# A change to a kernel

A Trainium2 kernel in raw Bass. Each change is traced through the code before it is run; then its result is given, and at the end why.

## The inputs

The reference program's inputs, by name, type and shape:

~~~text
L0_attn_x: float32 [32, 256, 128]
L0_attn_w_in: float32 [384, 128]
L0_attn_b_in: float32 [384]
L0_attn_w_out: float32 [128, 128]
L0_attn_b_out: float32 [128]
L0_ffn_router_w: float32 [64, 128]
L0_ffn_e_bias: float32 [64]
L0_ffn_Wg: float32 [64, 128, 64]
L0_ffn_Wu: float32 [64, 128, 64]
L0_ffn_Wd: float32 [64, 64, 128]
L0_ffn_SWg: float32 [128, 128]
L0_ffn_SWu: float32 [128, 128]
L0_ffn_SWd: float32 [128, 128]
L1_attn_Wq: float32 [4, 128, 128]
L1_attn_bq: float32 [4, 128]
L1_attn_Wk: float32 [4, 128, 128]
L1_attn_bk: float32 [4, 128]
L1_attn_Wv: float32 [4, 128, 128]
L1_attn_bv: float32 [4, 128]
L1_attn_Wo: float32 [4, 128, 128]
L1_attn_bo: float32 [4, 128]
L1_attn_u_bias: float32 [4, 16, 8]
L1_attn_W1: float32 [4, 512, 128]
L1_attn_b1: float32 [4, 512]
L1_attn_W2: float32 [4, 128, 512]
L1_attn_b2: float32 [4, 128]
L1_attn_ln1_w: float32 [4, 128]
L1_attn_ln1_b: float32 [4, 128]
L1_attn_ln2_w: float32 [4, 128]
L1_attn_ln2_b: float32 [4, 128]
L1_ffn_gate_w: float32 [8, 128]
L1_ffn_expert_w: float32 [8, 128, 128]
L1_ffn_expert_b: float32 [8, 128]
L1_ffn_combine_w: float32 [128, 128]
L2_attn_wq: float32 [128, 16, 8]
L2_attn_wk: float32 [128, 16, 8]
L2_attn_wv: float32 [128, 16, 8]
L2_attn_wo: float32 [128, 128]
L2_attn_omega: float32 [32, 8]
L2_attn_ln1_g: float32 [128]
L2_attn_ln1_b: float32 [128]
L2_attn_w1: float32 [128, 512]
L2_attn_b1: float32 [512]
L2_attn_w2: float32 [512, 128]
L2_attn_b2: float32 [128]
L2_attn_ln2_g: float32 [128]
L2_attn_ln2_b: float32 [128]
L2_ffn_w_gate: float32 [352, 128]
L2_ffn_w_up: float32 [352, 128]
L2_ffn_w_down: float32 [128, 352]
L3_attn_W: float32 [128, 384]
L3_attn_b: float32 [384]
L3_ffn_base_W: float32 [128, 128]
L3_ffn_base_b: float32 [128]
L3_ffn_disc_mu: float32 [8, 128]
L3_ffn_disc_sigma: float32 [8, 128]
L3_ffn_down_W: float32 [8, 128, 64]
L3_ffn_down_b: float32 [8, 64]
L3_ffn_up_W: float32 [8, 64, 128]
L3_ffn_up_b: float32 [8, 128]
L3_ffn_conv_W: float32 [8, 128, 128]
L3_ffn_conv_b: float32 [8, 128]
~~~

## The kernel

This version passes the check below. Parts that the changes do not touch are left out, as marked.

~~~python
import math
import concourse.bass as bass
from concourse import mybir
from contextlib import ExitStack
F32, BF16, I32 = mybir.dt.float32, mybir.dt.bfloat16, mybir.dt.int32
ALU = mybir.AluOpType
ACT = mybir.ActivationFunctionType
AX = mybir.AxisListType
P = 128
D = 128
SEQS, SEQ = 32, 256
TILES = SEQS * SEQ // P
QT = SEQ // P
BLK = 512
BT = BLK // P
BLOCKS = TILES // BT
HEADS, HD = 16, 8
# ... lines 18 to 21 left out
        self.eng = eng
    def link(self, ins):
        self.eng.drain()
def rows(buf, first, count):
    return buf[:, bass.ds(first, count), :]
def ln_stats(v, chain, src, stats, moments, done):
    nt = src.shape[1]
    for t in range(nt):
        ins = v.bn_stats(stats[:, t, :], src[:, t, :])
    chain.link(ins)
    for t in range(nt):
        ins = v.bn_aggr(moments[:, t, :], stats[:, t, :])
    ins.then_inc(done, 1)
def ln_rstd(g, chain, moments, veps, minus_half, rstd, eps, done, apart):
    nt = rstd.shape[1]
    g.sem_inc(apart, 1)
    chain.link(g.tensor_scalar_add(veps[:, 0:nt], moments[:, 0:nt, 1], eps))
    g.tensor_tensor(rstd[:, 0:nt], veps[:, 0:nt], minus_half[:, 0:nt], op=ALU.pow).then_inc(done, 1)
def ln_apply(v, src, moments, rstd, xn):
    for t in range(src.shape[1]):
        ins = v.tensor_scalar(xn[:, t, :], src[:, t, :], moments[:, t, 0:1], rstd[:, t:t + 1],
                              ALU.subtract, ALU.mult)
    return ins
# ... lines 45 to 47 left out
    def sb(self, name, shape, dt=F32):
        return self.stack.enter_context(self.nc.sbuf_tensor(self.tag + name, shape, dt))
    def ps(self, name, shape, dt=F32):
        return self.stack.enter_context(self.nc.psum_tensor(self.tag + name, shape, dt))
    def sem(self, names):
        made = [self.stack.enter_context(self.nc.semaphore(self.tag + n)) for n in names.split()]
        self.sems += made
        return made if len(made) > 1 else made[0]
# ... lines 56 to 59 left out
def rounds(eng, step, count, behind=False):
    step(-1, True, False, False)
    step(0, True, True, False)
    with eng.Fori(0, count - 2) as i:
        step(i + 1, True, True, behind)
    step(count - 1, False, True, behind)
    if behind:
        step(count, False, False, True)
def later(n, least):
    return not isinstance(n, int) or n >= least
# ... lines 70 to 72 left out
        stats = k.sb("stats", [P, BT, 6]); moments = k.sb("moments", [P, BT, 2])
        veps = k.sb("veps", [P, TILES]); mhalf = k.sb("mhalf", [P, TILES])
        setup, veps_done, rstd_done = k.sem("setup veps_done rstd_done")
# ... lines 76 to 81 left out
                g.tensor_tensor(core["rstd"][:, :], veps[:, :], mhalf[:, :], op=ALU.pow).then_inc(rstd_done, 1)
# ... lines 83 to 104 left out
    return v.tensor_tensor(dst, centred, wide("rstd"), op=ALU.mult)
QPART = [0, 1, 2, 0, 1, 0]
KPART = [0, 0, 0, 1, 1, 2]
def attention(nc, core, tag, store, eps, w, rel, layer=None):
# ... lines 109 to 111 left out
    W_IN = 16 * (14 if rel else 8)
    SCALE = float(HD) ** -0.5
    with ExitStack() as held:
        def sb(name, shape, dt=F32):
            return held.enter_context(nc.sbuf_tensor(tag + name, shape, dt))
        def ps(name, shape, dt=F32):
            return held.enter_context(nc.psum_tensor(tag + name, shape, dt))
        sems = []
        def sem(name):
            s = held.enter_context(nc.semaphore(tag + name))
            sems.append(s)
            return s
# ... lines 124 to 126 left out
        mhalf = sb("mhalf", [P, QT])
        maskq = sb("maskq", [P, P], BF16); maskk = sb("maskk", [P, P], BF16)
        esel = sb("esel", [P, HEADS, P], BF16)
        stats = sb("stats", [P, QT, 6]); moments = sb("moments", [P, QT, 2])
        veps = sb("veps", [P, QT]); rstd = sb("rstd", [P, QT])
        xn = sb("xn", [P, QT, D]); xnT = [sb(f"xnT{b}", [P, SEQ]) for b in range(2)]
# ... lines 133 to 144 left out
            lnw = sb("lnw", [P, 2]); u12 = sb("u12", [P, 2 * D])
# ... lines 146 to 157 left out
        AT = dict(T=ring[:, 0:SEQ], C0=bank[0], C1=bank[1], Q=pctx[:, 0:SEQ], K=ring[:, 0:SEQ],
# ... lines 159 to 185 left out
        with nc.Block() as block:
# ... lines 187 to 202 left out
                def step(n, b, half, qk, val, att, outp):
                    if not qk:
                        return
                    m = n + 2
                    sp.wait_ge(parts_done, m + 1)
                    if not isinstance(m, int) or m >= 2:
                        sp.wait_ge(pv_done, (m - 1) * GROUPS)
                    sp.dma_start(scratch[b].rearrange("c s p t -> p (c s) t"),
                                 parts[b][:, :, :, :].rearrange("p c s t -> p (c s) t")).then_inc(wrote[b], 16)
                    sp.wait_ge(wrote[b], (half + 2) * 16)
                    for c in range(6):
                        for comp, dst, part in ((0, sq[b], QPART[c]), (1, sk[b], KPART[c]),
                                                (2, sq[b], QPART[c]))[:NS]:
                            lo = c * HD + (48 if comp == 2 else 0)
                            sp.dma_start(dst[lo:lo + HD, :, :],
                                         scratch[b][comp, part].rearrange("(h r) t -> r h t", r=HD)
                                         ).then_inc(stack[b], 16)
# ... lines 220 to 384 left out
            def _(pe):
# ... lines 386 to 390 left out
                def step(n, b, half, qk, val, att, outp):
# ... lines 392 to 524 left out
                    if val:
                        pe.wait_ge(stack[vb], (half + 1 + b) * 16 * READS)
                        maxima(n + 1, vb, 0)
                    if att:
                        values(3)
                every_round(pe, step)
# ... lines 531 to 537 stand in the diff
        w1 = k.sb("w1", [P, CH * P]); w2 = k.sb("w2", [P, CH, D])
# ... lines 539 to 638 stand in the diff
        k = Held(nc, stack, tag)
        stats = k.sb("stats", [P, BT, 6]); moments = k.sb("moments", [P, BT, 2])
        veps = k.sb("veps", [P, BT]); rstd = k.sb("rstd", [P, BT]); mhalf = k.sb("mhalf", [P, BT])
        xn = k.sb("xn", [P, BT, D]); scaled = k.sb("scaled", [P, BT, D])
        gb = k.sb("gb", [P, 2, D])
        w_in, setup, apart, stats_done, rstd_done = k.sem("w_in setup apart stats_done rstd_done")
        with nc.Block() as block:
            if then == "add":
                @block.sync
                def _(sp):
                    sp.dma_start(gb[:, :, :], w.partition_broadcast(P)).then_inc(w_in, 16)
            @block.gpsimd
            def _(g):
                chain = Chain(g)
                g.memset(mhalf[:, :], -0.5).then_inc(setup, 1)
                g.wait_ge(setup, 1)
                with g.Fori(0, BLOCKS) as n:
                    g.wait_ge(stats_done, n + 1)
# ... lines 657 to 677 left out
def routed_experts(nc, core, tag, w):
    E, GR, EG, TOPK, KG = 64, 8, 8, 8, 4
    CH = E // 2
    OUT_AT, T_AT, LOGIT_AT, COEF_AT = 1, 4, 8, 29
    ROUTE_AT = 11
    with ExitStack() as stack:
# ... lines 684 to 687 left out
        stats = k.sb("stats", [P, BT, 6]); moments = k.sb("moments", [P, BT, 2])
        veps = k.sb("veps", [P, BT]); rstd = k.sb("rstd", [P, BT]); mhalf = k.sb("mhalf", [P, BT])
        xn = k.sb("xn", [P, BT, D]); nextT = k.sb("nextT", [P, BLK]); xnT = k.sb("xnT", [P, BLK])
# ... lines 691 to 695 left out
        rank = k.sb("rank", [P, BT * GR]); gmask = k.sb("gmask", [P, BT * GR])
        masked = k.sb("masked", [P, BT, E]); top = k.sb("top", [P, BT, 8]); left = k.sb("left", [P, BT, E])
        picked = k.sb("picked", [P, BT, E]); wsum = k.sb("wsum", [P, BT]); winv = k.sb("winv", [P, BT])
        coef = k.sb("coef", [P, BT, E]); crest = k.sb("crest", [P, BT, E])
# ... lines 700 to 702 left out
        silu = [k.sb(f"silu{b}", [P, BLK]) for b in range(2)]
        gated = k.sb("gated", [P, BLK]); hidden = [k.sb(f"hidden{b}", [P, BLK]) for b in range(2)]
        oT = k.sb("oT", [P, BLK])
        pG = [k.ps(f"pG{b}", [P, BLK]) for b in range(2)]; pU = [k.ps(f"pU{b}", [P, BLK]) for b in range(2)]
        pC = [k.ps(f"pC{b}", [P, BLK]) for b in range(2)]
        pO = k.ps("pO", [P, BLK]); misc = k.ps("misc", [P, BLK])
# ... lines 709 to 714 left out
        W_IN = 16 * 11
        with nc.Block() as block:
# ... lines 717 to 729 left out
                def step(n, ahead, now, back):
                    if ahead:
                        g.wait_ge(stats_done, n + 2)
                        ln_rstd(g, chain, moments, veps, mhalf, rstd, 1e-5, rstd_done, apart)
                rounds(g, step, BLOCKS, behind=True)
            @block.vector
            def _(v):
                chain = Chain(v)
                v.wait_ge(w_in, W_IN)
                def tt(out, a, b, op):
                    chain.link(v.tensor_tensor(out, a, b, op=op))
                def route(part, m):
# ... lines 742 to 754 left out
                    if part == 2:
# ... lines 756 to 758 left out
                        other = gs[:, :].rearrange("p (t o g) -> p t o g", o=1, g=GR).broadcast_to((P, BT, GR, GR))
# ... lines 760 to 883 left out
            def _(pe):
                pe.wait_ge(w_in, W_IN)
                ident, identb = core["ident"], core["identb"]
# ... lines 887 to 911 left out
                def step(n, ahead, now, back):
# ... lines 913 to 923 left out
                    for c in range(NC if now else 0):
# ... lines 925 to 927 left out
                        if ahead and c == T_AT:
                            if back:
                                pe.wait_ge(r_taken, n)
# ... lines 931 to 949 left out
                        make_T(m)
                        make_logits(m)
                        make_coef(m)
                    if back and not now:
                        make_out(n - 1)
                rounds(pe, step, BLOCKS, behind=True)
# ... lines 956 to 1177 stand in the diff
    HM = HEADS * M
    KS = float(HD) ** -0.25
    LOGM = -0.5 * math.log(M)
    row_moments(nc, core, tag + "m_", core["x"], 1e-5)
    with ExitStack() as stack:
        k = Held(nc, stack, tag)
# ... lines 1184 to 1192 left out
        pT = k.ps("pT", [P, BLK]); pF = [k.ps(f"pF{b}", [P, 2 * HM]) for b in range(2)]; pV = k.ps("pV", [P, BLK])
        pP = k.ps("pP", [P, BLK]); pK = k.ps("pK", [P, BLK])
        pN, pO = pK, pK
        (w_in, setup, wf_pe, wf_done, xn_done, t_pe, xnT_done, f_pe, sq_done,
         arg_done, ex_done, phi_done, v_done, pp_pe, phiT_done, kv_pe, kv_done, n_pe, ctx_done, c_pe, ctxT_done,
         o_pe) = k.sem(
# ... lines 1199 to 1201 left out
        W_IN = 16 * (4 + HEADS)
# ... lines 1203 to 1292 left out
                def step(n, ahead, now, back):
                    m = n + 1
                    if now:
                        act.wait_ge(pp_pe, n * QT + 1)
                        act.activation(phiT[:, 0, :], pP[:, :], ACT.Copy).then_inc(phiT_done, 1)
                    if ahead:
                        act.wait_ge(t_pe, m + 1)
                        act.activation(xnT[:, :], pT[:, 0:SEQ], ACT.Copy).then_inc(xnT_done, 1)
                    if now:
                        act.wait_ge(pp_pe, n * QT + 2)
                        act.activation(phiT[:, 1, :], pP[:, :], ACT.Copy).then_inc(phiT_done, 1)
                    if ahead:
                        lengths(m, 0)
                        exponentials(m, 0)
                        lengths(m, 1)
                    if now:
                        act.wait_ge(c_pe, n + 1)
                        act.activation(ctxT[:, :], pT[:, 0:SEQ], ACT.Copy).then_inc(ctxT_done, 1)
                    if ahead:
                        exponentials(m, 1)
# ... lines 1313 to 1385 left out
    I, B16 = 352, 16
# ... lines 1387 to 1395 left out
        xn = k.sb("xn", [P, BT, D]); xq = k.sb("xq", [P, BT, D]); xqT = k.sb("xqT", [P, BLK])
        amax = k.sb("amax", [P, WIDE // B16]); scl = k.sb("scl", [P, WIDE // B16]); inv = k.sb("inv", [P, WIDE // B16])
        mag = k.sb("mag", [P, WIDE]); low = k.sb("low", [P, WIDE]); high = k.sb("high", [P, WIDE])
        silu = [k.sb(f"silu{b}", [P, I]) for b in range(2)]
# ... lines 1400 to 1402 left out
        pT = k.ps("pT", [P, BLK])
        pG = [k.ps(f"pG{b}", [P, BLK]) for b in range(2)]; pU = [k.ps(f"pU{b}", [P, BLK]) for b in range(2)]
        pH = k.ps("pH", [P, BLK]); pO = k.ps("pO", [P, BLK])
# ... lines 1406 to 1429 left out
                def step(n, b, ahead, now, back):
                    if not ahead:
                        return
                    m, mb = n + 1, 1 - b
                    for t in range(BT):
                        g.wait_ge(silu_done, m * BT + t + 1)
                        if later(m, 2):
                            g.wait_ge(hq_done, m - 1)
                        g.sem_inc(apart, 1)
                        g.tensor_tensor(hid[mb][:, t, :], up[t % 2][:, :], silu[t % 2][:, :], op=ALU.mult
                                        ).then_inc(hid_done, 1)
# ... lines 1441 to 1564 left out
def one_head_attention(nc, core, tag, w):
    SCALE = float(D) ** -0.5
# ... lines 1567 to 1572 left out
        xn = k.sb("xn", [P, QT, D]); xnT = k.sb("xnT", [P, SEQ])
# ... lines 1574 to 1576 left out
        pT = k.ps("pT", [P, BLK]); pQ = k.ps("pQ", [P, BLK]); pK = k.ps("pK", [P, BLK]); pV = k.ps("pV", [P, BLK])
# ... lines 1578 to 1688 left out
def adapters(nc, core, tag, w):
    E, R = 8, 64
    W = R + D + D + 3
    row_moments(nc, core, tag + "m_", core["x"], 1e-5)
    with ExitStack() as stack:
# ... lines 1694 to 1699 left out
        xn = k.sb("xn", [P, QT, D]); xnT = k.sb("xnT", [P, SEQ]); sqr = k.sb("sqr", [P, SEQ])
        sum1 = k.sb("sum1", [P, 1]); sum2 = k.sb("sum2", [P, 1]); mean1 = k.sb("mean1", [P, 1])
        mean2 = k.sb("mean2", [P, 1])
        gain = k.sb("gain", [1, E]); best = k.sb("best", [1, E]); at = k.sb("at", [1, E], mybir.dt.uint32)
# ... lines 1704 to 1706 left out
        pT = k.ps("pT", [P, BLK]); pL = k.ps("pL", [P, BLK]); pB = k.ps("pB", [P, BLK]); pH = k.ps("pH", [P, BLK])
# ... lines 1708 to 1712 left out
        W_IN = 16 * 11
        DOWN, UP, CONV, BD, BU, BC = 0, R, R + D, R + 2 * D, R + 2 * D + 1, R + 2 * D + 2
        with nc.Block() as block:
# ... lines 1716 to 1798 left out
            def _(pe):
                ident = core["ident"]
                pe.wait_ge(w_in, W_IN)
                pe.wait_ge(disc_done, 1)
                def step(n, ahead, now, back):
# ... lines 1804 to 1809 left out
                    if ahead:
# ... lines 1811 to 1813 left out
                        ins.then_inc(t_pe, 1)
# ... lines 1815 to 1818 left out
                    if ahead:
# ... lines 1820 to 1822 left out
                        pe.matmul(pL[0:1, 0:E], onescol[:, :], square[:, :], start=False, stop=True).then_inc(l_pe, 1)
# ... lines 1824 to 1830 left out
                    if now:
                        pe.wait_ge(yT_done, n + 1)
                        if later(n, 1):
                            pe.wait_ge(x_done, n)
                        for t in range(QT):
                            ins = pe.transpose(pR[:, t * P:(t + 1) * P], yT[:, t * P:(t + 1) * P], ident)
# ... lines 1837 to 1853 stand in the diff
    return {n[len(prefix):]: x for n, x in a.items() if n.startswith(prefix)}
def stage_a0(nc, core, a):
    attention(nc, core, "a0_", core["x"], 1e-5, part_of(a, "a0_"), False)
def stage_f0(nc, core, a):
    routed_experts(nc, core, "f0_", part_of(a, "f0_"))
def stage_a1(nc, core, a):
    normalise(nc, core, "i1_", core["x"], 1e-5, "init")
    with nc.Fori(0, 4) as layer:
        attention(nc, core, "a1_", core["h"], 1e-6, part_of(a, "a1_"), True, layer)
        feed_forward(nc, core, "f1_", core["h"], 1e-6, part_of(a, "f1_"), True, layer)
def stage_r1(nc, core, a):
# ... lines 1865 to 1872 stand in the diff
    one_head_attention(nc, core, "a3_", part_of(a, "a3_"))
def stage_f3(nc, core, a):
    adapters(nc, core, "f3_", part_of(a, "f3_"))
def load_core(nc, a, pool):
    core = {}
    x = pool("x_store", [P, TILES, D])
    h = pool("h_store", [P, TILES, D])
    ident = pool("ident", [P, P])
    identb = pool("identb", [P, P], BF16)
    core["mean"], core["rstd"] = pool("row_mean", [P, TILES]), pool("row_rstd", [P, TILES])
    got = nc.alloc_semaphore("core_in")
    with nc.Block() as block:
        @block.sync
        def _(sp):
            sp.dma_start(ident[:, :], a["ident"]).then_inc(got, 16)
            sp.dma_start(identb[:, :], a["identb"]).then_inc(got, 16)
            for c in range(8):
                sp.dma_start(x[:, c * 8:(c + 1) * 8, :],
                             a["x"].rearrange("s (t p) d -> p (s t) d", p=P)[:, c * 8:(c + 1) * 8, :]
                             ).then_inc(got, 16)
            sp.wait_ge(got, 160)
    core.update(x=x, h=h, ident=ident[:, :], identb=identb[:, :])
    for name in ("maskq", "maskk", "esel", "turn", "kturn", "tri", "selhm", "sell", "diag", "iota8"):
        core[name] = a[name]
# ... lines 1897 to 1994 left out
    core = load_core(nc, a, lambda name, shape, dt=F32: nc.alloc_sbuf_tensor(name, shape, dt))
# ... lines 1996 to 2020 left out
~~~

## The check

Each version is built for the chip and then run in the instruction-level simulator with its race detector on. The run must end, and the outputs must be finite and agree with the reference within bounds. A version can fail by a data race, a semaphore race, a deadlock, NaN or inf, wrong values, a read of memory that it has not written, or a refusal by the build. The simulator fills memory that was never written with NaN and refuses most reads of bytes that still belong to an earlier tile.

## Change 1, to the kernel above

~~~diff
--- before.py
+++ after.py
@@ -531,7 +531,7 @@
         for s in sems:
             nc.gpsimd.sem_clear(s)
         nc.all_engine_barrier()
-def feed_forward(nc, core, tag, store, eps, w, add_to_store, layer=None):
+def feed_forward(nc, core, tag, store, eps, w, add_to_store, layer=None, gb=None):
     CH = 4
     with ExitStack() as stack:
         k = Held(nc, stack, tag)
@@ -539,100 +539,145 @@
         lnw = k.sb("lnw", [P, 2]); b1 = k.sb("b1", [P, CH]); b2 = k.sb("b2", [P, 1])
         stats = k.sb("stats", [P, BT, 6]); moments = k.sb("moments", [P, BT, 2])
         veps = k.sb("veps", [P, BT]); rstd = k.sb("rstd", [P, BT]); mhalf = k.sb("mhalf", [P, BT])
-        xn = k.sb("xn", [P, BT, D]); xnT = k.sb("xnT", [P, BLK])
+        xn = k.sb("xn", [P, BT, D]); xnT = [k.sb(f"xnT{b}", [P, BLK]) for b in range(2)]
         act_out = k.sb("act_out", [P, CH, BLK]); oT = k.sb("oT", [P, BLK])
+        if gb is not None:
+            gain = k.sb("gain", [P, 2, D]); out = k.sb("out", [P, BT, D]); scaled = k.sb("scaled", [P, BT, D])
+            stats2 = k.sb("stats2", [P, BT, 6]); moments2 = k.sb("moments2", [P, BT, 2])
+            veps2 = k.sb("veps2", [P, BT]); rstd2 = k.sb("rstd2", [P, BT])
         pT = k.ps("pT", [P, BLK]); pH = [k.ps(f"pH{c}", [P, BLK]) for c in range(CH)]
-        pO = k.ps("pO", [P, BLK]); pR = k.ps("pR", [P, BLK])
+        pO = [k.ps(f"pO{b}", [P, BLK]) for b in range(2)]; pR = k.ps("pR", [P, BLK])
         (w_in, setup, apart, stats_done, rstd_done, xn_done, t_pe, xnT_done, h_pe, gelu_done, o_pe, o_done,
-         r_pe, r_taken) = k.sem("w_in setup apart stats_done rstd_done xn_done t_pe xnT_done h_pe gelu_done "
-                                "o_pe o_done r_pe r_taken")
-        W_IN = 16 * 5
+         r_pe, r_taken, stats2_done, rstd2_done, out_done, affine_done, x_done) = k.sem(
+            "w_in setup apart stats_done rstd_done xn_done t_pe xnT_done h_pe gelu_done "
+            "o_pe o_done r_pe r_taken stats2_done rstd2_done out_done affine_done x_done")
+        W_IN = 16 * (5 if gb is None else 6)
         with nc.Block() as block:
             @block.sync
             def _(sp):
-                for dst, name in ((w1[:, :], "w1"), (w2[:, :, :], "w2"), (lnw[:, :], "ln"), (b1[:, :], "b1"),
+                for dst, name in ((lnw[:, :], "ln"), (w1[:, :], "w1"), (b1[:, :], "b1"), (w2[:, :, :], "w2"),
                                   (b2[:, :], "b2")):
                     sp.dma_start(dst, w[name] if layer is None else w[name][layer]).then_inc(w_in, 16)
+                if gb is not None:
+                    sp.dma_start(gain[:, :, :], gb.partition_broadcast(P)).then_inc(w_in, 16)
             @block.gpsimd
             def _(g):
                 chain = Chain(g)
                 g.memset(mhalf[:, :], -0.5).then_inc(setup, 1)
                 g.wait_ge(setup, 1)
-                def step(n, ahead, now, back):
-                    if ahead:
-                        g.wait_ge(stats_done, n + 2)
+                g.wait_ge(w_in, W_IN)
+                def step(n, b):
+                    if gb is not None and within(n - 1):
+                        g.wait_ge(stats2_done, n)
+                        ln_rstd(g, chain, moments2, veps2, mhalf, rstd2, eps, rstd2_done, apart)
+                    if within(n + 3):
+                        g.wait_ge(stats_done, n + 4)
                         ln_rstd(g, chain, moments, veps, mhalf, rstd, eps, rstd_done, apart)
-                rounds(g, step, BLOCKS)
+                    if gb is not None and within(n - 1):
+                        g.wait_ge(out_done, n)
+                        if later(n, 2):
+                            g.wait_ge(x_done, n - 1)
+                        chain.link(g.tensor_tensor(scaled[:, :, :], out[:, :, :],
+                                                   gain[:, 0:1, :].broadcast_to((P, BT, D)), op=ALU.mult))
+                        g.tensor_tensor(scaled[:, :, :], scaled[:, :, :],
+                                        gain[:, 1:2, :].broadcast_to((P, BT, D)), op=ALU.add).then_inc(affine_done, 1)
+                deep(g, step)
             @block.vector
             def _(v):
                 chain = Chain(v)
-                def step(n, ahead, now, back):
-                    if ahead:
-                        m = n + 1
-                        src = rows(store, m * BT, BT)
-                        v.drain()
-                        ln_stats(v, chain, src, stats, moments, stats_done)
-                        v.wait_ge(rstd_done, m + 1)
-                        if later(m, 1):
-                            v.wait_ge(xnT_done, m)
-                        ln_apply(v, src, moments, rstd, xn).then_inc(xn_done, 1)
-                    if now:
-                        v.wait_ge(r_pe, n + 1)
-                        dst = rows(store, n * BT, BT)
+                def step(n, b):
+                    if within(n + 2):
+                        v.wait_ge(rstd_done, n + 3)
+                        if later(n, -1):
+                            v.wait_ge(t_pe, n + 2)
+                        ln_apply(v, rows(store, (n + 2) * BT, BT), moments, rstd, xn).then_inc(xn_done, 1)
+                    if within(n - 1):
+                        v.wait_ge(r_pe, n)
                         got = pR[:, :].rearrange("p (t d) -> p t d", d=D)
-                        if add_to_store:
-                            v.tensor_tensor(dst, got, dst, op=ALU.add).then_inc(r_taken, 1)
+                        if gb is not None:
+                            ln_stats(v, chain, got, stats2, moments2, stats2_done)
                         else:
-                            v.tensor_copy(dst, got).then_inc(r_taken, 1)
-                rounds(v, step, BLOCKS)
+                            dst = rows(store, (n - 1) * BT, BT)
+                            if add_to_store:
+                                v.tensor_tensor(dst, got, dst, op=ALU.add).then_inc(r_taken, 1)
+                            else:
+                                v.tensor_copy(dst, got).then_inc(r_taken, 1)
+                    v.drain()
+                    if within(n + 3):
+                        ln_stats(v, chain, rows(store, (n + 3) * BT, BT), stats, moments, stats_done)
+                    if gb is not None and within(n - 2):
+                        v.wait_ge(affine_done, n - 1)
+                        dst = rows(core["x"], (n - 2) * BT, BT)
+                        v.tensor_tensor(dst, scaled[:, :, :], dst, op=ALU.add).then_inc(x_done, 1)
+                    if gb is not None and within(n - 1):
+                        v.wait_ge(rstd2_done, n)
+                        if later(n, 2):
+                            v.wait_ge(affine_done, n - 1)
+                        ln_apply(v, got, moments2, rstd2, out).then_inc(r_taken, 1)
+                        v.sem_inc(out_done, 1)
+                deep(v, step)
+                if gb is not None:
+                    v.wait_ge(affine_done, BLOCKS)
+                    dst = rows(core["x"], (BLOCKS - 1) * BT, BT)
+                    v.tensor_tensor(dst, scaled[:, :, :], dst, op=ALU.add)
             @block.scalar
             def _(act):
                 act.wait_ge(w_in, W_IN)
-                def step(n, ahead, now, back):
-                    if now:
-                        for c in range(CH):
-                            act.wait_ge(h_pe, n * CH + c + 1)
+                def step(n, b):
+                    for c in range(CH):
+                        if c == CH - 1:
+                            if within(n + 2):
+                                act.wait_ge(t_pe, n + 3)
+                                act.activation(xnT[b][:, :], pT[:, :], ACT.Identity, bias=lnw[:, 1:2], scale=lnw[:, 0:1]
+                                               ).then_inc(xnT_done, 1)
+                            if within(n):
+                                act.wait_ge(o_pe, n + 1)
+                                if later(n, 1):
+                                    act.wait_ge(r_pe, n)
+                                act.activation(oT[:, :], pO[b][:, :], ACT.Identity, bias=b2[:, 0:1]).then_inc(o_done, 1)
+                        if within(n + 1):
+                            act.wait_ge(h_pe, (n + 1) * CH + c + 1)
                             act.activation(act_out[:, c, :], pH[c][:, :], ACT.Gelu, bias=b1[:, c:c + 1]
                                            ).then_inc(gelu_done, 1)
-                    if ahead:
-                        act.wait_ge(t_pe, n + 2)
-                        act.activation(xnT[:, :], pT[:, :], ACT.Identity, bias=lnw[:, 1:2], scale=lnw[:, 0:1]
-                                       ).then_inc(xnT_done, 1)
-                    if now:
-                        act.wait_ge(o_pe, n + 1)
-                        if later(n, 1):
-                            act.wait_ge(r_pe, n)
-                        act.activation(oT[:, :], pO[:, :], ACT.Identity, bias=b2[:, 0:1]).then_inc(o_done, 1)
-                rounds(act, step, BLOCKS)
+                deep(act, step)
             @block.tensor
             def _(pe):
                 pe.wait_ge(w_in, W_IN)
-                def step(n, ahead, now, back):
-                    if now:
-                        pe.wait_ge(xnT_done, n + 1)
-                        for c in range(CH):
-                            pe.matmul(pH[c][:, :], w1[:, c * P:(c + 1) * P], xnT[:, :], start=True, stop=True
+                ident = core["ident"]
+                def step(n, b):
+                    if not add_to_store and within(n):
+                        if later(n, 2):
+                            pe.wait_ge(o_done, n - 1)
+                        pe.matmul(pO[b][:, :], ident, xnT[b][:, :], start=True, stop=False)
+                    for c in range(CH):
+                        if within(n):
+                            pe.wait_ge(gelu_done, n * CH + c + 1)
+                            if c == 0 and add_to_store and later(n, 2):
+                                pe.wait_ge(o_done, n - 1)
+                            ins = pe.matmul(pO[b][:, :], w2[:, c, :], act_out[:, c, :],
+                                            start=(c == 0 and add_to_store), stop=(c == CH - 1))
+                            if c == CH - 1:
+                                ins.then_inc(o_pe, 1)
+                        if within(n + 1):
+                            if c == 0:
+                                pe.wait_ge(xnT_done, n + 2)
+                            pe.matmul(pH[c][:, :], w1[:, c * P:(c + 1) * P], xnT[1 - b][:, :], start=True, stop=True
                                       ).then_inc(h_pe, 1)
-                        if not add_to_store:
-                            pe.matmul(pO[:, :], core["ident"], xnT[:, :], start=True, stop=False)
-                    if ahead:
-                        pe.wait_ge(xn_done, n + 2)
-                        for t in range(BT):
-                            ins = pe.transpose(pT[:, t * P:(t + 1) * P], xn[:, t, :], core["ident"])
-                        ins.then_inc(t_pe, 1)
-                    if now:
-                        for c in range(CH):
-                            pe.wait_ge(gelu_done, n * CH + c + 1)
-                            ins = pe.matmul(pO[:, :], w2[:, c, :], act_out[:, c, :],
-                                            start=(c == 0 and add_to_store), stop=(c == CH - 1))
-                        ins.then_inc(o_pe, 1)
-                        pe.wait_ge(o_done, n + 1)
-                        if later(n, 1):
-                            pe.wait_ge(r_taken, n)
-                        for t in range(BT):
-                            ins = pe.transpose(pR[:, t * P:(t + 1) * P], oT[:, t * P:(t + 1) * P], core["ident"])
-                        ins.then_inc(r_pe, 1)
-                rounds(pe, step, BLOCKS)
+                        if c == 1 and within(n - 1):
+                            pe.wait_ge(o_done, n)
+                            if later(n, 2):
+                                pe.wait_ge(r_taken, n - 1)
+                            for t in range(BT):
+                                ins = pe.transpose(pR[:, t * P:(t + 1) * P], oT[:, t * P:(t + 1) * P], ident)
+                            ins.then_inc(r_pe, 1)
+                        if c == 2 and within(n + 2):
+                            pe.wait_ge(xn_done, n + 3)
+                            if later(n, -1):
+                                pe.wait_ge(xnT_done, n + 2)
+                            for t in range(BT):
+                                ins = pe.transpose(pT[:, t * P:(t + 1) * P], xn[:, t, :], ident)
+                            ins.then_inc(t_pe, 1)
+                deep(pe, step)
         k.clear()
 def normalise(nc, core, tag, src_store, eps, then, w=None):
     with ExitStack() as stack:
@@ -956,222 +1001,170 @@
         k.clear()
 def top2_experts(nc, core, tag, w):
     E = 8
-    EV = 5
     with ExitStack() as stack:
         k = Held(nc, stack, tag)
         we = k.sb("we", [P, E * D]); wgate = k.sb("wgate", [P, E]); wc = k.sb("wc", [P, D])
-        tri = k.sb("tri", [P, E * E])
-        be = k.sb("be", [3, E * D]); bpart = k.sb("bpart", [3, 3, E * D], BF16); brest = k.sb("brest", [3, E * D])
-        bpick = k.sb("bpick", [3, E * D]); b3 = k.sb("b3", [3, E * D], BF16); ones3 = k.sb("ones3", [3, P], BF16)
+        be = k.sb("be", [P, E * D]); tri = k.sb("tri", [P, E * E])
         stats = k.sb("stats", [P, BT, 6]); moments = k.sb("moments", [P, BT, 2])
         veps = k.sb("veps", [P, BT]); rstd = k.sb("rstd", [P, BT]); mhalf = k.sb("mhalf", [P, BT])
-        xn = k.sb("xn", [P, BT, D]); xnT = [k.sb(f"xnT{b}", [P, BLK]) for b in range(2)]
+        xn = k.sb("xn", [P, BT, D]); xnT = k.sb("xnT", [P, BLK])
         lg = k.sb("lg", [P, BT, E]); mx = k.sb("mx", [P, BT]); ex = k.sb("ex", [P, BT, E])
         sm = k.sb("sm", [P, BT]); inv = k.sb("inv", [P, BT]); pr = k.sb("pr", [P, BT, E])
         more = k.sb("more", [P, BT * E, E]); same = k.sb("same", [P, BT * E, E]); rank = k.sb("rank", [P, BT, E])
-        coef = [k.sb(f"coef{b}", [P, BT, E]) for b in range(2)]
+        coef = k.sb("coef", [P, BT, E])
+        pre = [k.sb(f"pre{b}", [P, E * D]) for b in range(2)]
         silu = [k.sb(f"silu{b}", [P, E, D]) for b in range(2)]
-        part = [k.sb(f"part{b}", [P, E - EV, D]) for b in range(2)]
+        part = [k.sb(f"part{b}", [P, E, D]) for b in range(2)]
         mixed = [k.sb(f"mixed{b}", [P, D]) for b in range(2)]; mixT = k.sb("mixT", [P, D])
-        acc = [k.sb(f"acc{b}", [P, D]) for b in range(2)]
         pT = k.ps("pT", [P, BLK]); pL = k.ps("pL", [P, BLK])
         pE = [k.ps(f"pE{b}", [P, E * D]) for b in range(2)]
         pM = k.ps("pM", [P, BLK]); pO = k.ps("pO", [P, BLK])
-        (w_in, setup, apart, bias_done, stats_done, rstd_done, xn_done, t_pe, xnT_done, logit_pe, max_done, exp_done,
-         coef_done, e_pe, silu_done, part_done, mixed_done, m_pe, mixT_done, o_pe, x_done
-         ) = k.sem("w_in setup apart bias_done stats_done rstd_done xn_done t_pe xnT_done logit_pe max_done exp_done "
-                   "coef_done e_pe silu_done part_done mixed_done m_pe mixT_done o_pe x_done")
+        (w_in, setup, apart, stats_done, rstd_done, xn_done, t_pe, xnT_done, logit_pe, max_done, exp_done,
+         coef_done, e_pe, pre_done, silu_done, part_done, mixed_done, m_pe, mixT_done, o_pe, x_done
+         ) = k.sem("w_in setup apart stats_done rstd_done xn_done t_pe xnT_done logit_pe max_done exp_done "
+                   "coef_done e_pe pre_done silu_done part_done mixed_done m_pe mixT_done o_pe x_done")
         W_IN = 16 * 5
         with nc.Block() as block:
             @block.sync
             def _(sp):
-                for dst, src in ((be, w["be"].partition_broadcast(3)), (wgate, w["gate"]),
-                                 (tri, core["tri"].partition_broadcast(P)), (we, w["we"]), (wc, w["wc"])):
+                for dst, src in ((we, w["we"]), (wgate, w["gate"]), (wc, w["wc"]),
+                                 (be, w["be"].partition_broadcast(P)), (tri, core["tri"].partition_broadcast(P))):
                     sp.dma_start(dst[:, :], src).then_inc(w_in, 16)
             @block.gpsimd
             def _(g):
                 chain = Chain(g)
                 g.memset(mhalf[:, :], -0.5).then_inc(setup, 1)
-                g.memset(ones3[:, :], 1.0).then_inc(setup, 1)
-                g.wait_ge(setup, 2)
-                def step(n, b):
-                    if within(n + 2):
-                        g.wait_ge(stats_done, n + 3)
+                g.wait_ge(setup, 1)
+                def step(n, ahead, now, back):
+                    if ahead:
+                        g.wait_ge(stats_done, n + 2)
                         ln_rstd(g, chain, moments, veps, mhalf, rstd, 1e-5, rstd_done, apart)
-                    if within(n):
-                        g.wait_ge(coef_done, n + 1)
+                    if now:
                         for t in range(BT):
+                            g.wait_ge(coef_done, n + 1)
                             g.wait_ge(silu_done, n * BT + t + 1)
-                            if t >= 2 or later(n, 1):
-                                g.wait_ge(m_pe, n * BT + t - 1)
-                            g.tensor_tensor(part[t % 2][:, :, :], silu[t % 2][:, EV:E, :],
-                                            coef[b][:, t, EV:E].unsqueeze(2).broadcast_to((P, E - EV, D)), op=ALU.mult
+                            g.sem_inc(apart, 1)
+                            if t >= 2:
+                                g.wait_ge(mixed_done, n * BT + t - 1)
+                            g.tensor_tensor(part[t % 2][:, :, :], silu[t % 2][:, :, :],
+                                            coef[:, t, :].unsqueeze(2).broadcast_to((P, E, D)), op=ALU.mult
                                             ).then_inc(part_done, 1)
-                piped(g, step)
+                rounds(g, step, BLOCKS)
             @block.vector
             def _(v):
                 chain = Chain(v)
                 v.wait_ge(w_in, W_IN)
                 def tt(out, a, b, op):
                     chain.link(v.tensor_tensor(out, a, b, op=op))
-                chain.link(v.tensor_copy(bpart[:, 0, :], be[:, :]))
-                tt(brest[:, :], be[:, :], bpart[:, 0, :], ALU.subtract)
-                chain.link(v.tensor_copy(bpart[:, 1, :], brest[:, :]))
-                tt(bpart[:, 2, :], brest[:, :], bpart[:, 1, :], ALU.subtract)
-                chain.link(v.tensor_scalar(bpick[:, :], bpart[:, 0, :], core["ident"][0:3, 0:1], None, ALU.mult))
-                chain.link(v.scalar_tensor_tensor(out=brest[:, :], in0=bpart[:, 1, :], scalar=core["ident"][0:3, 1:2],
-                                                  in1=bpick[:, :], op0=ALU.mult, op1=ALU.add))
-                v.scalar_tensor_tensor(out=b3[:, :], in0=bpart[:, 2, :], scalar=core["ident"][0:3, 2:3],
-                                       in1=brest[:, :], op0=ALU.mult, op1=ALU.add).then_inc(bias_done, 1)
-                def statistics(m):
-                    src = rows(core["x"], m * BT, BT)
-                    tt(src, src, rows(core["h"], m * BT, BT), ALU.add)
-                    ln_stats(v, chain, src, stats, moments, stats_done)
-                def shifted(m):
-                    v.wait_ge(logit_pe, m + 1)
+                def route(n):
+                    v.wait_ge(logit_pe, n + 1)
                     logits = pL[:, 0:BT * E].rearrange("p (t e) -> p t e", e=E)
                     chain.link(v.tensor_reduce(mx[:, :], logits, op=ALU.max, axis=AX.X))
                     v.tensor_tensor(lg[:, :, :], logits, mx[:, :].unsqueeze(2).broadcast_to((P, BT, E)),
                                     op=ALU.subtract).then_inc(max_done, 1)
-                def chosen(m, b):
-                    v.wait_ge(exp_done, m + 1)
+                    v.wait_ge(exp_done, n + 1)
                     chain.link(v.tensor_reduce(sm[:, :], ex[:, :, :], op=ALU.add, axis=AX.X))
                     chain.link(v.reciprocal(inv[:, :], sm[:, :]))
                     tt(pr[:, :, :], ex[:, :, :], inv[:, :].unsqueeze(2).broadcast_to((P, BT, E)), ALU.mult)
                     other = pr[:, :, :].unsqueeze(2).broadcast_to((P, BT, E, E))
                     own = pr[:, :, :].unsqueeze(3).broadcast_to((P, BT, E, E))
-                    v.tensor_tensor(more[:, :, :].rearrange("p (t g) h -> p t g h", g=E), other, own, op=ALU.is_gt)
+                    tt(more[:, :, :].rearrange("p (t g) h -> p t g h", g=E), other, own, ALU.is_gt)
                     tt(same[:, :, :].rearrange("p (t g) h -> p t g h", g=E), other, own, ALU.is_equal)
                     flat = same[:, :, :].rearrange("p (t g) h -> p t (g h)", g=E)
                     tt(flat, flat, tri[:, :].unsqueeze(1).broadcast_to((P, BT, E * E)), ALU.mult)
                     tt(more[:, :, :], more[:, :, :], same[:, :, :], ALU.add)
                     chain.link(v.tensor_reduce(rank[:, :, :].rearrange("p t e -> p (t e)"), more[:, :, :],
                                                op=ALU.add, axis=AX.X))
-                    v.scalar_tensor_tensor(out=coef[b][:, :, :], in0=rank[:, :, :], scalar=2.0, in1=pr[:, :, :],
-                                           op0=ALU.is_lt, op1=ALU.mult).then_inc(coef_done, 1)
+                    chain.link(v.tensor_scalar(rank[:, :, :], rank[:, :, :], 2.0, None, ALU.is_lt))
+                    v.tensor_tensor(coef[:, :, :], rank[:, :, :], pr[:, :, :], op=ALU.mult).then_inc(coef_done, 1)
+                def mix(n):
+                    for t in range(BT + 1):
+                        if t < BT:
+                            v.wait_ge(e_pe, n * BT + t + 1)
+                            v.tensor_tensor(pre[t % 2][:, :], pE[t % 2][:, :], be[:, :], op=ALU.add
+                                            ).then_inc(pre_done, 1)
+                        if t >= 1:
+                            v.wait_ge(part_done, n * BT + t)
+                            if t >= 3:
+                                v.wait_ge(m_pe, n * BT + t - 2)
+                            v.tensor_reduce(mixed[(t - 1) % 2][:, :],
+                                            part[(t - 1) % 2][:, :, :].rearrange("p e d -> p d e"),
+                                            op=ALU.add, axis=AX.X).then_inc(mixed_done, 1)
+                def step(n, ahead, now, back):
+                    m = n + 1
                     v.drain()
-                def mix(n, b, t):
-                    v.wait_ge(silu_done, n * BT + t + 1)
-                    s, c = silu[t % 2], coef[b]
-                    chain.link(v.tensor_scalar(acc[0][:, :], s[:, 0, :], c[:, t, 0:1], None, ALU.mult))
-                    for e in range(1, EV - 1):
-                        chain.link(v.scalar_tensor_tensor(out=acc[e % 2][:, :], in0=s[:, e, :], scalar=c[:, t, e:e + 1],
-                                                          in1=acc[1 - e % 2][:, :], op0=ALU.mult, op1=ALU.add))
-                    if t >= 2 or later(n, 1):
-                        v.wait_ge(m_pe, n * BT + t - 1)
-                    v.scalar_tensor_tensor(out=mixed[t % 2][:, :], in0=s[:, EV - 1, :], scalar=c[:, t, EV - 1:EV],
-                                           in1=acc[EV % 2][:, :], op0=ALU.mult, op1=ALU.add).then_inc(mixed_done, 1)
-                def add_out(o):
-                    dst = rows(core["x"], o * BT, BT)
-                    v.wait_ge(o_pe, (o + 1) * BT)
-                    v.tensor_tensor(dst, pO[:, :].rearrange("p (t d) -> p t d", d=D), dst, op=ALU.add
-                                    ).then_inc(x_done, 1)
-                def step(n, b):
-                    v.drain()
-                    if within(n + 2):
-                        statistics(n + 2)
-                    if within(n + 1):
-                        shifted(n + 1)
-                    if within(n):
-                        mix(n, b, 0)
-                    if within(n + 2):
-                        v.wait_ge(rstd_done, n + 3)
-                        if later(n, -1):
-                            v.wait_ge(t_pe, n + 2)
-                        ln_apply(v, rows(core["x"], (n + 2) * BT, BT), moments, rstd, xn).then_inc(xn_done, 1)
-                    if within(n):
-                        mix(n, b, 1)
-                    if within(n + 1):
-                        v.drain()
-                        chosen(n + 1, 1 - b)
-                    if within(n):
-                        mix(n, b, 2)
-                    if later(n, 1):
-                        add_out(n - 1)
-                    if within(n):
-                        mix(n, b, 3)
-                piped(v, step)
+                    if now:
+                        route(n)
+                    if ahead:
+                        src = rows(core["x"], m * BT, BT)
+                        tt(src, src, rows(core["h"], m * BT, BT), ALU.add)
+                        ln_stats(v, chain, src, stats, moments, stats_done)
+                        v.wait_ge(rstd_done, m + 1)
+                        if now:
+                            v.wait_ge(t_pe, n + 1)
+                        ln_apply(v, src, moments, rstd, xn).then_inc(xn_done, 1)
+                    if now:
+                        mix(n)
+                        dst = rows(core["x"], n * BT, BT)
+                        v.wait_ge(o_pe, n * BT + BT)
+                        tt(dst, pO[:, :].rearrange("p (t d) -> p t d", d=D), dst, ALU.add)
+                        v.sem_inc(x_done, 1)
+                rounds(v, step, BLOCKS)
             @block.scalar
             def _(act):
                 act.wait_ge(w_in, W_IN)
-                def take_mixed(q):
-                    act.wait_ge(m_pe, q + 1)
-                    act.activation(mixT[:, :], pM[:, 0:D], ACT.Copy).then_inc(mixT_done, 1)
-                def step(n, b):
-                    for t in range(BT):
-                        if t >= 2 and within(n):
-                            take_mixed(n * BT + t - 2)
-                        if t < 2 and later(n, 1):
-                            take_mixed(n * BT + t - 2)
-                        if within(n):
-                            act.wait_ge(e_pe, n * BT + t + 1)
-                            if t >= 2 or later(n, 1):
-                                act.wait_ge(part_done, n * BT + t - 1)
-                                act.wait_ge(mixed_done, n * BT + t - 1)
-                            act.activation(silu[t % 2][:, :, :].rearrange("p e d -> p (e d)"), pE[t % 2][:, :],
+                def step(n, ahead, now, back):
+                    m = n + 1
+                    if now:
+                        act.wait_ge(max_done, n + 1)
+                        act.activation(ex[:, :, :], lg[:, :, :], ACT.Exp).then_inc(exp_done, 1)
+                    for t in range(BT + 2):
+                        if now and t < BT:
+                            act.wait_ge(pre_done, n * BT + t + 1)
+                            act.activation(silu[t % 2][:, :, :].rearrange("p e d -> p (e d)"), pre[t % 2][:, :],
                                            ACT.Silu).then_inc(silu_done, 1)
-                        if t == 0 and within(n + 1):
-                            act.wait_ge(max_done, n + 2)
-                            act.activation(ex[:, :, :], lg[:, :, :], ACT.Exp).then_inc(exp_done, 1)
-                    if within(n + 2):
-                        act.wait_ge(t_pe, n + 3)
-                        act.activation(xnT[b][:, :], pT[:, :], ACT.Copy).then_inc(xnT_done, 1)
-                piped(act, step)
+                        if now and t >= 2:
+                            act.wait_ge(m_pe, n * BT + t - 1)
+                            act.activation(mixT[:, :], pM[:, 0:D], ACT.Copy).then_inc(mixT_done, 1)
+                        if ahead and t == BT - 1:
+                            act.wait_ge(t_pe, m + 1)
+                            act.activation(xnT[:, :], pT[:, :], ACT.Copy).then_inc(xnT_done, 1)
+                rounds(act, step, BLOCKS)
             @block.tensor
             def _(pe):
                 pe.wait_ge(w_in, W_IN)
-                pe.wait_ge(setup, 2)
-                pe.wait_ge(bias_done, 1)
-                ident = core["ident"]
-                def experts(n, b, t):
-                    if t >= 2 or later(n, 1):
-                        pe.wait_ge(silu_done, n * BT + t - 1)
-                    for half in range(2):
-                        out, cols = pE[t % 2][:, half * BLK:(half + 1) * BLK], slice(half * BLK, (half + 1) * BLK)
-                        pe.matmul(out, ones3[:, :], b3[:, cols], start=True, stop=False)
-                        ins = pe.matmul(out, xnT[b][:, t * P:(t + 1) * P], we[:, cols], start=False, stop=True)
-                    ins.then_inc(e_pe, 1)
-                def turn_mixed(q, t):
-                    pe.wait_ge(mixed_done, q + 1)
-                    pe.wait_ge(part_done, q + 1)
-                    if later(q, 1):
-                        pe.wait_ge(mixT_done, q)
-                    pe.matmul(pM[:, 0:D], mixed[t % 2][:, :], ident, start=True, stop=False)
-                    for e in range(E - EV):
-                        ins = pe.matmul(pM[:, 0:D], part[t % 2][:, e, :], ident, start=False, stop=(e == E - EV - 1))
-                    ins.then_inc(m_pe, 1)
-                def combine(o, q, t):
-                    pe.wait_ge(mixT_done, q + 1)
-                    if t % BT == 0 and later(o, 1):
-                        pe.wait_ge(x_done, o)
-                    pe.matmul(pO[:, (t % BT) * D:(t % BT + 1) * D], mixT[:, :], wc[:, :], start=True, stop=True
-                              ).then_inc(o_pe, 1)
-                def step(n, b):
-                    if within(n + 1):
-                        pe.wait_ge(xnT_done, n + 2)
-                        if later(n, 0):
-                            pe.wait_ge(max_done, n + 1)
+                def step(n, ahead, now, back):
+                    m = n + 1
+                    if now:
+                        pe.wait_ge(xnT_done, n + 1)
                         for t in range(BT):
-                            ins = pe.matmul(pL[:, t * E:(t + 1) * E], xnT[1 - b][:, t * P:(t + 1) * P], wgate[:, :],
+                            ins = pe.matmul(pL[:, t * E:(t + 1) * E], xnT[:, t * P:(t + 1) * P], wgate[:, :],
                                             start=True, stop=True)
                         ins.then_inc(logit_pe, 1)
-                    for t in range(BT):
-                        back = within(n) if t >= 2 else later(n, 1)
-                        o = n if t >= 2 else n - 1
-                        if back:
-                            turn_mixed(n * BT + t - 2, t)
-                        if within(n):
-                            experts(n, b, t)
-                        if back:
-                            combine(o, n * BT + t - 2, t - 2)
-                        if t == 2 and within(n + 2):
-                            pe.wait_ge(xn_done, n + 3)
-                            if later(n, -1):
-                                pe.wait_ge(xnT_done, n + 2)
+                    for t in range(BT + 2):
+                        if now and t < BT:
+                            if t >= 2:
+                                pe.wait_ge(pre_done, n * BT + t - 1)
+                            elif later(n, 1):
+                                pe.wait_ge(pre_done, n * BT)
+                            for half in range(2):
+                                ins = pe.matmul(pE[t % 2][:, half * BLK:(half + 1) * BLK], xnT[:, t * P:(t + 1) * P],
+                                                we[:, half * BLK:(half + 1) * BLK], start=True, stop=True)
+                            ins.then_inc(e_pe, 1)
+                        if now and t >= 2:
+                            pe.wait_ge(mixed_done, n * BT + t - 1)
+                            if later(n, 1):
+                                pe.wait_ge(x_done, n)
+                            pe.transpose(pM[:, 0:D], mixed[t % 2][:, :], core["ident"]).then_inc(m_pe, 1)
+                            pe.wait_ge(mixT_done, n * BT + t - 1)
+                            pe.matmul(pO[:, (t - 2) * D:(t - 1) * D], mixT[:, :], wc[:, :], start=True, stop=True
+                                      ).then_inc(o_pe, 1)
+                        if ahead and t == BT - 1:
+                            pe.wait_ge(xn_done, m + 1)
                             for u in range(BT):
-                                ins = pe.transpose(pT[:, u * P:(u + 1) * P], xn[:, u, :], ident)
+                                ins = pe.transpose(pT[:, u * P:(u + 1) * P], xn[:, u, :], core["ident"])
                             ins.then_inc(t_pe, 1)
-                piped(pe, step)
+                rounds(pe, step, BLOCKS)
         k.clear()
 def performer(nc, core, tag, w):
     M = 32
@@ -1837,17 +1830,14 @@
                         ins.then_inc(r_pe, 1)
                 rounds(pe, step, SEQS)
         k.clear()
-def piped(eng, step):
-    step(-2, 0)
-    step(-1, 1)
-    step(0, 0)
-    with eng.Fori(0, (BLOCKS - 4) // 2) as i:
-        step(i * 2 + 1, 1)
-        step(i * 2 + 2, 0)
-    step(BLOCKS - 3, 1)
-    step(BLOCKS - 2, 0)
-    step(BLOCKS - 1, 1)
-    step(BLOCKS, 0)
+def deep(eng, step):
+    for n in range(-3, 3):
+        step(n, n % 2)
+    with eng.Fori(0, (BLOCKS - 6) // 2) as i:
+        step(i * 2 + 3, 1)
+        step(i * 2 + 4, 0)
+    for n in range(BLOCKS - 3, BLOCKS + 2):
+        step(n, n % 2)
 def within(n, first=0):
     return not isinstance(n, int) or first <= n < BLOCKS
 def part_of(a, prefix):
@@ -1865,8 +1855,7 @@
     top2_experts(nc, core, "r1_", part_of(a, "r1_"))
 def stage_l2(nc, core, a):
     performer(nc, core, "p2_", part_of(a, "p2_"))
-    feed_forward(nc, core, "g2_", core["h"], 1e-6, part_of(a, "g2_"), False)
-    normalise(nc, core, "n2_", core["h"], 1e-6, "add", a["n2_gb"])
+    feed_forward(nc, core, "g2_", core["h"], 1e-6, part_of(a, "g2_"), False, None, a["n2_gb"])
 def stage_q2(nc, core, a):
     fp4_feed_forward(nc, core, "q2_", part_of(a, "q2_"))
 def stage_a3(nc, core, a):
~~~

### Trace

1. The diff, hunk by hunk.
 - `feed_forward` gains `gb`. `xnT` and `pO` become pairs, new SBUF tiles appear (`gain`, `out`, `scaled`, `stats2`, `moments2`, `veps2`, `rstd2`), and five semaphores are added.
 - All its engines move from `rounds` to `deep`.
 - `top2_experts` goes to a shallower schedule. `be` is broadcast on 128 partitions, `pre` is added, `part` covers all eight experts, `xnT` and `coef` are single, and the bias matmul is gone.
 - `piped` is replaced by `deep`.
 - `stage_l2` drops `normalise` and passes `a["n2_gb"]` to `feed_forward`.

2. PSUM space. `feed_forward` holds pT 1, pH 4, pO 2 and pR 1, which is 8 banks. `top2_experts` holds pT, pL, two pE of 2 banks each, pM and pO, also 8. Both fit exactly. In `top2_experts`, SBUF gives back about 20 KiB on the bias chain (`be`, `bpart`, `brest`, `bpick`, `b3`) and takes `be` 4, `pre` 8 and about 5 more for `part`.

3. `top2_experts`, the expert pipeline. Can ACT overwrite `silu[t % 2]` while gpsimd reads tile t-2? ACT waits only on `pre_done`. VectorE issues pre(t) after its `v.wait_ge(part_done, n * BT + t)` of the previous trip; at t=2 that trip awaited `n*BT+1`, so tile 0 has been read. The same chain frees `pre[t % 2]`. `pE` reuse waits `pre_done`, `n*BT+t-1` for t>=2 and `n*BT` otherwise, and `n*BT` covers every tile of the previous block. No hole here.

4. `top2_experts`, the rest. `mixed[0]` for tile 2 waits `m_pe >= n*BT+1`, and across blocks `o_pe` covers it. Reuse of `part` waits `mixed_done`, or the next `coef_done`, which VectorE issues after the reduces. `xnT` is rewritten after `t_pe`, and those transposes follow the expert matmuls; the Trainium skill (TensorE page) says matmuls complete in program order. `v.sem_inc(x_done, 1)` follows `tt`, which ends in `eng.drain()`, so that increment is sound.

5. `deep`, by hand. BLOCKS = 64/4 = 16. The prologue runs n=-3..2. The loop has (16-6)//2 = 5 trips, giving n=3..12 with parities 1, 0. The epilogue is `range(BLOCKS - 3, BLOCKS + 2)` = 13, 14, 15, 16, 17. The last step is n=17.

6. `feed_forward` without `gb`. At n=-3 VectorE makes stats of block 0. At n=-2 it applies them, PE transposes (`xn_done` 1), and ACT writes `xnT[0]`. At n=-1, b=1, PE reads `xnT[1 - b]` = `xnT[0]` after `xnT_done` 1.
 - At n=0 `pH[0]` is overwritten after `gelu_done` 1.
 - `act_out[c]` is rewritten after `h_pe`, which PE increments behind the w2 matmul that reads it.
 - `pT` waits `xnT_done` n+2, `xn` waits `t_pe` n+2, `pO[b]` waits `o_done` n-1, and `oT` waits `r_pe` n.
 - At n=16 PE fills `pR` for block 15 and VectorE takes it. At n=17 nothing remains for this form.
 This form closes.

7. `feed_forward` with `gb`, waits. GpSimd at n waits `stats2_done` n, which VectorE raises before its `rstd2_done` wait; stats of block n+3 come between, and they depend on nothing later. `scaled` for block n-1 waits `x_done` n-1, raised by VectorE's add of block n-2, which is issued before the ln_apply that feeds `out`. There is no cycle. The `stats2` sequence has a drain between bn_stats and bn_aggr, and `v.drain()` stands before `ln_apply` reads `moments2`.
 The operands are legal: GpSimd touches only SBUF, and `gain` is behind `W_IN` = 96.

8. How does gpsimd learn that `out` is complete? The lines are `ln_apply(v, got, moments2, rstd2, out).then_inc(r_taken, 1)` followed by `v.sem_inc(out_done, 1)`. GpSimd waits `out_done` n and then reads all of `out`.
 The completion increment on the last tensor_scalar goes to `r_taken`; `out_done` is raised by a standalone instruction with no drain in front. The Trainium skill's PSUM page classes semaphore operations as sequencer-only and says such a trailing increment fires once earlier work is dispatched, not completed, unless a drain stands between. At n=1, four tensor_scalars of block 0 may be in flight when `out_done` reaches 1. GpSimd has no wait on `r_taken`, and its earlier waits (`rstd2`, `stats_done`) precede the writes. The write of `out` and the read by the first `tensor_tensor` are therefore unordered. This is unlike step 4, where a drain precedes the increment.

9. The end of the add to x. At n=17 `within(n - 2)` = `within(15)` holds, so VectorE waits `affine_done` 16 and adds `scaled` to rows of block 15. After `deep(v, step)` the tail waits `affine_done, BLOCKS` (16 again, already met) and adds the same `scaled` to block 15 again. All blocks 0..14 are added once, at n=2..16; block 15 is added twice, a finite but wrong result.

10. Ordering of those two adds. The order inside step 17 is `v.drain()`, the add, then nothing, since `within(16)` is false. The tail's `wait_ge` concerns gpsimd's semaphore, and no drain or wait on `x_done` separates the two instructions. The second reads `dst`, which the first writes. The VectorE page says its pipeline flush does not make a same-engine read-after-write safe. This is a second unordered pair on x, and it exists on every run of `stage_l2`.

11. Remaining places. The removed `normalise` wrote only x here by its "add" form, as far as the call shows; whether a later stage wants a changed h is not printed. The eps is the same 1e-6 for both norms. `x_done` ends at 16, and no increment beyond it is waited for.

12. Weighing. The first stages should run clean, including `top2_experts` and the layered `feed_forward`. In `stage_l2` the unprotected `out_done` is met first, at block 0, and the undrained double add comes at its end. The double add would also spoil the last 512 rows if races were ignored, which makes wrong values the runner-up. The forecast is a data race report, with `out` between VectorE and GpSimd as the first place and x block 15 as the second.

Verdict before the run: it fails with a data race (chance of passing: 4 in 100).

### Result

The version failed with a data race.

~~~text
RaceCondition: Single-core race (core 0)
READ(g2_out) without proper synchronization with prior op WRITE(g2_out) which is DVE instruction #8189, but this READ is only synchronized with DVE instructions through #8188.
Prior Instruction I-9939 : DVE TensorScalarPtr wait:S[g2_rstd2_done]>=1 out=[dt.float32@g2_out_set:[[512, 128], [1, 128]]] in=[dt.float32@g2_pR_set:[[512, 128], [1, 128]], dt.float32@g2_moments2_set:[[8, 128], [1, 1]], dt.float32@g2_rstd2_set:[[4, 128], [1, 1]]] op0=AluOpType.subtract reverse0=False op1=AluOpType.mult reverse1=False apply_transpose=False is_tensor_scalar_addr=False is_scalar_tensor_tensor=False is_tensor_tensor_scan=False negate_second_output=False 
Current Instruction I-9746 :  PL TensorTensor wait:S[g2_out_done]>=1 out=[dt.float32@g2_scaled_set:[[512, 128], [1, 512]]] in=[dt.float32@g2_out_set:[[512, 128], [1, 512]], dt.float32@g2_gain_set:[[256, 128], [0, 4], [1, 128]]] op=AluOpType.mult 
~~~

## Trying a fix

Step 8 found it: DVE #8189, I-9939, is the last write of `g2_out`; PL I-9746 reads while synchronized only through #8188. GpSimd must wait on that write's completion, already counted by `r_taken`. Steps 9 and 10's repeated x add goes too.

~~~diff
--- before.py
+++ after.py
@@ -575,5 +575,5 @@
                         ln_rstd(g, chain, moments, veps, mhalf, rstd, eps, rstd_done, apart)
                     if gb is not None and within(n - 1):
-                        g.wait_ge(out_done, n)
+                        g.wait_ge(r_taken, n)
                         if later(n, 2):
                             g.wait_ge(x_done, n - 1)
@@ -615,10 +615,5 @@
                             v.wait_ge(affine_done, n - 1)
                         ln_apply(v, got, moments2, rstd2, out).then_inc(r_taken, 1)
-                        v.sem_inc(out_done, 1)
                 deep(v, step)
-                if gb is not None:
-                    v.wait_ge(affine_done, BLOCKS)
-                    dst = rows(core["x"], (BLOCKS - 1) * BT, BT)
-                    v.tensor_tensor(dst, scaled[:, :, :], dst, op=ALU.add)
             @block.scalar
             def _(act):
~~~

With `gb`, `r_taken` rises once per block on the last `tensor_scalar`, so `r_taken >= n` means `out` of block n-1 is complete; PE's wait for n-1 is unchanged. Step 17 already adds block 15, so each block is now added once. No space or cyclic wait is added. The remaining risk is a left-out later stage that reads `h`, which `feed_forward` no longer writes here, or a race that the first one hid. Passing is likely. Chance of passing: 88 in 100.

The patched version passed the check.

The pass confirms the patch, but its two hunks ran together, so the removal of the tail is not proven alone; nothing was run on a chip. It cures the fault and keeps the fused schedule. "The last write of `g2_out`" is false of #8189: its `rstd2_done` wait marks the first of four slices, and `r_taken` sits on the fourth. The worry over `h` guessed at left-out lines. `out_done` stays declared, unused.

## Why change 1 failed

The Trainium skill's PSUM page gives the rule: a sequencer-only increment fires when earlier work is dispatched, so a completion increment belongs on the producing instruction or on a drain. By that page a chip could also read a stale `out`. Nothing protected this handoff before the change, because `out` and `out_done` came with it; `feed_forward` then attached `r_taken` to the instruction that wrote the store.

The trace in hindsight. Step 8 decided it and names the reported pair, down to block 0, but it slips where it lists `rstd2` among the earlier waits of GpSimd: GpSimd writes `rstd2` itself and waits `stats2_done`. The result settles the doubt about `out_done`. It does not settle steps 9 and 10: recounted, n=17 adds block 15 and the tail adds it again. The patched version lacks that tail, so it has neither the double add nor the undrained pair; their own effect was not run. Step 11 rested on left-out lines of `normalise`.

To carry over. When a fused stage hands a buffer to another engine through a standalone `sem_inc`, check that the consumer knows the last write complete, for example by a drain before the `sem_inc`, or by a wait of the consumer on the increment attached to the last write. When a peeled schedule already runs the final block, check that the old tail does not repeat it.
